# A change to a kernel

A Trainium2 kernel in Tile for eight cores. Each change is traced through the code before it is run; then its result is given, and at the end why.

## The inputs

From the reference program:

~~~python
kernel_name = 'mk_sandwich_d1_jaxref_r8_27681c'
~~~

The reference program's inputs, by name, type and shape, before any split over the cores:

~~~text
L0_attn_x: bfloat16 [16, 256, 256]
L0_attn_wq_codes: bfloat16 [256, 2048]
L0_attn_wq_scales: bfloat16 [8, 2048]
L0_attn_bq: bfloat16 [2048]
L0_attn_wk_codes: bfloat16 [256, 2048]
L0_attn_wk_scales: bfloat16 [8, 2048]
L0_attn_bk: bfloat16 [2048]
L0_attn_wv_codes: bfloat16 [256, 2048]
L0_attn_wv_scales: bfloat16 [8, 2048]
L0_attn_bv: bfloat16 [2048]
L0_attn_wo_codes: bfloat16 [2048, 256]
L0_attn_wo_scales: bfloat16 [64, 256]
L0_attn_bo: bfloat16 [256]
L0_ffn_gate_weight: bfloat16 [64, 256]
L0_ffn_Wg: bfloat16 [64, 176, 256]
L0_ffn_Wu: bfloat16 [64, 176, 256]
L0_ffn_Wd: bfloat16 [64, 256, 176]
L0_ffn_Sg: bfloat16 [352, 256]
L0_ffn_Su: bfloat16 [352, 256]
L0_ffn_Sd: bfloat16 [256, 352]
~~~

## The kernel

This version passes the check below.

~~~python
import math
import concourse.bass as bass
from concourse import mybir
from concourse.libnrt import PhysicalAddress
from concourse.masks import make_identity
from concourse.replica_groups import get_dma_mask_from_physical, logical_to_physical_core_id
FP = mybir.dt.float32
BF = mybir.dt.bfloat16
U32 = mybir.dt.uint32
I32 = mybir.dt.int32
I16 = mybir.dt.int16
ALU = mybir.AluOpType
ACT = mybir.ActivationFunctionType
AX = mybir.AxisListType
PSUM = bass.MemoryType.PSUM
DRAM = bass.MemoryType.DRAM
RG = [list(range(8))]
NH = 16
def route_to_rank0(tc, cc, sem, dst, src):
    for arm in tc.SwitchCoreId([mybir.EngineType.Pool]):
        rank = arm.logical % 8
        base = arm.logical - rank
        phys = [logical_to_physical_core_id(base + r, arm.node_id_4) for r in range(8)]
        masks = [get_dma_mask_from_physical(phys[r], phys[0]) for r in range(1, 8)]
        if rank:
            to = PhysicalAddress.from_phys(phys[0])
            cc.remote_dma(dst[:, rank - 1], src, remote_sem=sem, pid=to.pnc, routing_id=to.rid, dma_engine_mask=masks[rank - 1])
        else:
            cc.wait_inc(sem, sum(bin(m).count("1") for m in masks), acquire=[dst])
EPS = 1e-5
def input_shard_spec():
    a = ("core_a", "core_b", "hbm")
    return {
        "L0_ffn_Wg": (a, None, None),
        "L0_ffn_Wu": (a, None, None),
        "L0_ffn_Wd": (a, None, None),
    }
def kernel(tc, ins, outs):
    nc = tc.nc
    out = outs[0]
    pid = nc.partition_id()
    V, S, G, T = nc.vector, nc.scalar, nc.gpsimd, nc.tensor
    dma = nc.sync.dma_start
    x = ins["L0_attn_x"]
    SCALE = 1.0 / math.sqrt(128.0)
    with (
        tc.sbuf_pool(name="per", bufs=1) as per,
        tc.tile_pool(name="wk", bufs=2) as wk,
        tc.tile_pool(name="dr", bufs=1, space=DRAM) as dr,
    ):
        raw_cm = tc.tile_pool(name="raw", bufs=1, side="right")
        raw = raw_cm.__enter__()
        pa_cm = tc.tile_pool(name="pa", bufs=1)
        pa = pa_cm.__enter__()
        ps_cm = tc.tile_pool(name="ps", bufs=2, space=PSUM)
        ps = ps_cm.__enter__()
        def psg(shape, dt=FP, name="g"):
            return ps.tile(shape, dt, tag="g", bufs=3, name=name)
        def pss(shape, dt=FP, name="s"):
            return ps.tile(shape, dt, tag="s", bufs=2, name=name)
        xt = per.tile([128, 4, 256], BF, name="xt")
        for i2 in range(2):
            dma(
                out=xt[:, 2 * i2 : 2 * i2 + 2, :],
                in_=x[bass.ds(pid + 8 * i2, 1)].rearrange("b (t p) d -> p (b t) d", p=128),
            )
        wqkv = {n: [] for n in "qkv"}
        scq = {n: [] for n in "qkv"}
        braw = per.tile([48, 128], BF, name="braw")
        for hg in range(4):
            cs = slice(hg * 512, hg * 512 + 512)
            for n in "qkv":
                w = pa.tile([128, 2, 512], BF, name=f"w{n}{hg}")
                sc = pa.tile([128, 512], BF, tag="sc", bufs=12, name="sc")
                q = nc.scalar.dma_start if hg == 0 and n != "v" else dma
                q(out=w[:], in_=ins[f"L0_attn_w{n}_codes"].rearrange("(p k) f -> p k f", k=2)[:, :, cs])
                sv = ins[f"L0_attn_w{n}_scales"][:, cs]
                (nc.scalar.dma_start if hg == 0 and n == "q" else dma)(out=sc[:], in_=sv.unsqueeze(1).to_broadcast([8, 16, 512]))
                wqkv[n].append(w)
                scq[n].append(sc)
            if hg == 0:
                for i, n in enumerate("qkv"):
                    dma(out=braw[16 * i : 16 * i + 16], in_=ins[f"L0_attn_b{n}"].rearrange("(h d) -> h d", d=128))
        wo = per.tile([128, 16, 256], BF, name="wo")
        dma(out=wo[:], in_=ins["L0_attn_wo_codes"].rearrange("(k p) f -> p k f", p=128))
        sv = ins["L0_attn_wo_scales"].rearrange("(k b) f -> b k f", b=4)
        wosc = pa.tile([128, 16, 256], BF, name="wosc")
        for b in range(4):
            dma(out=wosc[32 * b : 32 * b + 32], in_=sv[b : b + 1].to_broadcast([32, 16, 256]))
        bo = per.tile([1, 256], BF, name="bo")
        dma(out=bo[:], in_=ins["L0_attn_bo"].rearrange("(o f) -> o f", o=1))
        gwr = per.tile([64, 256], BF, name="gwr")
        dma(out=gwr[:], in_=ins["L0_ffn_gate_weight"][:, :])
        sgr = raw.tile([88, 4, 256], BF, name="sgr")
        sur = raw.tile([88, 4, 256], BF, name="sur")
        sdr = raw.tile([128, 2, 352], BF, name="sdr")
        dma(out=sgr[:], in_=ins["L0_ffn_Sg"].rearrange("(k p) f -> p k f", p=88))
        dma(out=sur[:], in_=ins["L0_ffn_Su"].rearrange("(k p) f -> p k f", p=88))
        dma(out=sdr[:], in_=ins["L0_ffn_Sd"].rearrange("(k p) f -> p k f", p=128))
        wgr = raw.tile([88, 16, 256], BF, name="wgr")
        wur = raw.tile([88, 16, 256], BF, name="wur")
        wdr = raw.tile([128, 16, 176], BF, name="wdr")
        dma(out=wgr[:], in_=ins["L0_ffn_Wg"].rearrange("e (k p) f -> p (e k) f", p=88))
        dma(out=wur[:], in_=ins["L0_ffn_Wu"].rearrange("e (k p) f -> p (e k) f", p=88))
        dma(out=wdr[:], in_=ins["L0_ffn_Wd"].rearrange("e (k p) f -> p (e k) f", p=128))
        def rstd_of(mv, n, name):
            r = wk.tile([128, n], FP, tag="rstd", name=name)
            V.tensor_scalar(r[:], mv[:, :, 1], EPS, None, ALU.add)
            G.tensor_tensor(r[:], r[:], mhalf[:, 0:n], ALU.pow)
            return r
        def normed(dst, src, mv, r):
            nm = wk.tile([128, 1], FP, tag="nm", name="nm")
            V.scalar_tensor_tensor(nm[:], mv[:, 1, 0:1], -1.0, r[:, 1:2], ALU.mult, ALU.mult)
            S.activation(dst[:, 1, :], src[:, 1, :], ACT.Identity, bias=nm[:], scale=r[:, 1:2])
            V.tensor_scalar(dst[:, 0, :], src[:, 0, :], mv[:, 0, 0:1], r[:, 0:1], ALU.subtract, ALU.mult)
        def stats(mv, i, src):
            st = wk.tile([128, 6], FP, tag="bst", bufs=4, name="bst")
            V.bn_stats(st[:], src)
            V.bn_aggr(mv[:, i, :], st[:])
        def deq(n, hg, eng):
            w = wqkv[n][hg]
            eng.tensor_tensor(w[:], w[:], scq[n][hg][:].unsqueeze(1).to_broadcast([128, 2, 512]), ALU.mult)
        ms = tc.manual_schedule()
        ms.__enter__()
        mhalf = per.tile([128, 4], FP, name="mhalf")
        G.memset(mhalf[:], -0.5)
        ident = per.tile([128, 128], BF, name="ident")
        make_identity(nc, ident[:])
        xn = per.tile([128, 4, 256], BF, name="xn")
        xT = per.tile([128, 2, 512], BF, name="xT")
        mvx = []
        for b in range(2):
            mv0 = wk.tile([128, 2, 2], FP, tag="mv", name="mv0")
            for tt in range(2):
                stats(mv0, tt, xt[:, 2 * b + tt, :])
            mvx.append((mv0, rstd_of(mv0, 2, "r0")))
        deq("q", 0, V)
        for b in range(2):
            mv0, r0 = mvx[b]
            pt = psg([128, 2, 256], BF, name="xTp")
            for tt in range(2):
                t = 2 * b + tt
                V.tensor_scalar(xn[:, t, :], xt[:, t, :], mv0[:, tt, 0:1], r0[:, tt : tt + 1], ALU.subtract, ALU.mult)
                for k in range(2):
                    T.transpose(pt[:, k, tt * 128 : tt * 128 + 128], xn[:, t, :].rearrange("p (c k) -> p k c", k=2)[:, k, :], ident[:])
            S.copy(xT[:, :, b * 256 : b * 256 + 256], pt[:])
            if b == 0:
                deq("k", 0, V)
                bqk = per.tile([128, 48], FP, name="bqk")
                bt = psg([128, 48], BF, name="bTp")
                T.transpose(bt[:], braw[:], ident[0:48, 0:48])
                V.tensor_copy(bqk[:], bt[:])
                deq("v", 0, V)
        bvT = per.tile([128, 16], BF, name="bvT")
        V.tensor_copy(bvT[:], bqk[:, 32:48])
        for hg in range(1, 4):
            deq("v", hg, G)
        identf = ones = tri = onesE = pcol_i = pcol = colE = colJ = row_i = row = selE = sel = HM = colH = selX = hi_pos = row0 = ioH = ioL = jq = gtab = gown = cf = coef = allx = yd = zz = A2 = None
        def const_side():
            nonlocal identf, ones, tri, onesE, pcol_i, pcol, colE, colJ, row_i, row, selE, sel, HM, colH, selX, hi_pos, row0, ioH, ioL, jq, gtab, gown, cf, coef, allx, yd, zz, A2
            identf = per.tile([128, 128], FP, name="identf")
            make_identity(nc, identf[:])
            ones = per.tile([128, 128], BF, name="ones")
            G.memset(ones[:], 1.0)
            yield
            tri = per.tile([128, 128], BF, name="tri")
            G.affine_select(out=tri[:], in_=ones[:], pattern=[[1, 128]], compare_op=ALU.is_ge, fill=0.0, base=0, channel_multiplier=-1)
            onesE = per.tile([128, 63], BF, name="onesE")
            G.memset(onesE[:], 0.0)
            yield
            G.memset(onesE[:, 31:32], 1.0)
            pcol_i = per.tile([128, 1], I32, name="pcol_i")
            G.iota(pcol_i[:], pattern=[[0, 1]], base=0, channel_multiplier=1)
            pcol = per.tile([128, 1], FP, name="pcol")
            yield
            G.tensor_copy(pcol[:], pcol_i[:])
            def fiota(name, shape, pattern, base=0, dt=FP, rr=None, **kw):
                t = per.tile(shape, dt, name=name)
                G.iota(t[:] if rr is None else t[:].rearrange(rr, **kw), pattern=pattern, base=base, channel_multiplier=0, allow_small_or_imprecise_dtypes=True)
                return t
            colE = fiota("colE", [128, 128], [[0, 16], [1, 8]], rr="p (q e) -> p q e", e=8)
            colJ = fiota("colJ", [128, 128], [[1, 16], [0, 8]], rr="p (q e) -> p q e", e=8)
            row_i = per.tile([128, 2], I32, name="row_i")
            yield
            V.tensor_scalar(row_i[:, 0:1], pcol_i[:], 7, None, ALU.bitwise_and)
            V.tensor_scalar(row_i[:, 1:2], pcol_i[:], 3, None, ALU.logical_shift_right)
            row = per.tile([128, 2], FP, name="row")
            G.tensor_copy(row[:], row_i[:])
            yield
            selE = per.tile([128, 128], BF, name="selE")
            V.tensor_scalar(selE[:], colE[:], row[:, 0:1], None, ALU.is_equal)
            sel = per.tile([128, 128], BF, name="sel")
            V.scalar_tensor_tensor(sel[:], colJ[:], row[:, 1:2], selE[:], ALU.is_gt, ALU.mult)
            yield
            HM = per.tile([96, 12, 8], BF, name="HM")
            colH = fiota("colH", [96, 96], [[1, 12], [0, 8]], rr="p (q e) -> p q e", e=8)
            V.tensor_scalar(HM[:].rearrange("p a b -> p (a b)"), colH[:], row[0:96, 1:2], None, ALU.is_equal)
            yield
            selX = per.tile([96, 8, 8], BF, name="selX")
            V.tensor_copy(selX[:], selE[0:96, 0:8].unsqueeze(1).to_broadcast([96, 8, 8]))
            hi_pos = per.tile([96, 1], FP, name="hi_pos")
            V.tensor_scalar(hi_pos[:], row[0:96, 1:2], 0.5, None, ALU.is_gt)
            yield
            V.tensor_scalar(selX[:, 0, :], selX[:, 0, :], hi_pos[:], None, ALU.mult)
            row0 = per.tile([96, 1], FP, name="row0")
            V.tensor_scalar(row0[:], pcol[0:96], 0.5, None, ALU.is_lt)
            ioH = fiota("ioH", [128, 96], [[1, 12], [0, 8]], dt=I16, rr="p (q e) -> p q e", e=8)
            yield
            ioL = fiota("ioL", [128, 64], [[1, 8], [0, 8]], dt=I16, rr="p (q e) -> p q e", e=8)
            jq = [fiota(f"jq{hb}", [128, 16, 64], [[128, 16], [0, 64]], base=128 + 2048 * hb, dt=BF) for hb in range(2)]
            gtab = fiota("gtab", [32, 8, 4], [[2, 8], [16, 2], [1, 2]], rr="p r (a b) -> p r a b", b=2)
            gown = per.tile([32, 4], FP, name="gown")
            V.tensor_copy(gown[:].rearrange("p (o f) -> p o f", o=1), gtab[:, bass.ds(pid, 1), :])
            yield
            cf = per.tile([32, 4], BF, name="cf")
            V.tensor_scalar(cf[:], gown[:], pcol[0:32], None, ALU.is_gt)
            coef = per.tile([32, 4, 128], BF, name="coef")
            G.tensor_copy(coef[:], cf[:].unsqueeze(2).to_broadcast([32, 4, 128]))
            yield
            allx = dr.tile([4224, 320], BF, name="allx")
            yd = [dr.tile([4224, 256], BF, name=f"yd{c}") for c in range(2)]
            zz = per.tile([128, 320], BF, name="zz")
            G.memset(zz[:], 0.0)
            yield
            dma(out=allx[0:128, :], in_=zz[:])
            [dma(out=y[:].rearrange("(a p) f -> p a f", p=128), in_=zz[:, 0:256].unsqueeze(1).to_broadcast([128, 33, 256])) for y in yd]
            A2 = per.tile([8, 96], FP, name="A2")
            G.memset(A2[:], 0.0)
            yield
        oT = per.tile([128, NH, 512], BF, name="oT")
        qk_t = {}
        v_t = {}
        on_t = {}
        vvs = [pa.tile([128, 2, 4, 132], BF, name=f"vv{i}") for i in range(3)]
        for vv in vvs:
            V.memset(vv[:, :, :, 128:129], 1.0)
        def qk_head(b, hg, j):
            if j == 0:
                qk_t[b, hg] = pa.tile([128, 2, 4, 256], BF, tag="qk", bufs=3, name="qk")
            h = hg * 4 + j
            p = psg([128, 2, 256])
            for i, n in enumerate("qk"):
                for k in range(2):
                    T.matmul(p[:, i, :], wqkv[n][hg][:, k, j * 128 : j * 128 + 128], xT[:, k, b * 256 : b * 256 + 256], start=(k == 0), stop=(k == 1))
            for i in range(2):
                if i == 1 and j % 2 == 1:
                    V.tensor_scalar(qk_t[b, hg][:, i, j, :], p[:, i, :], bqk[:, 16 * i + h : 16 * i + h + 1], None, ALU.add)
                else:
                    S.activation(qk_t[b, hg][:, i, j, :], p[:, i, :], ACT.Identity, bias=bqk[:, 16 * i + h : 16 * i + h + 1])
        def v_tile(b, hg, tt):
            if tt == 0:
                v_t[b, hg] = vvs[(b * 4 + hg) % 3]
            t = 2 * b + tt
            p = psg([128, 512])
            for k in range(2):
                T.matmul(p[:], xT[:, k, t * 128 : t * 128 + 128], wqkv["v"][hg][:, k, :], start=(k == 0), stop=(k == 1))
            V.tensor_copy(v_t[b, hg][:, tt, :, 0:128], p[:].rearrange("p (h d) -> p h d", d=128))
        def qkv(b, hg):
            return [lambda j=j: qk_head(b, hg, j) for j in range(4)] + [lambda tt=tt: v_tile(b, hg, tt) for tt in range(2)]
        def scores(b, hg, jp):
            pT = pa.tile([128, 2, 2, 256], BF, tag="pT", bufs=3, name="pT")
            qk = qk_t[b, hg]
            for jj in range(2):
                sp = pss([128, 2, 256], name="sp")
                for kt in range(2):
                    T.matmul(sp[:, kt, :], qk[:, 1, jp * 2 + jj, kt * 128 : kt * 128 + 128], qk[:, 0, jp * 2 + jj, :], start=True, stop=True)
                S.activation(pT[:, jj], sp[:], ACT.Exp, scale=SCALE)
            return pT
        def av(b, hg, jp, pT, qt):
            vt = v_t[b, hg]
            if jp == 0 and qt == 0:
                on_t[b, hg] = wk.tile([128, 2, 4, 128], BF, tag="on", bufs=2, name="on")
            on = on_t[b, hg]
            op = ps.tile([128, 2, 129], FP, tag="o", bufs=2, name="op")
            for jj in range(2):
                for kt in range(2):
                    T.matmul(op[:, jj, :], pT[:, jj, kt, qt * 128 : qt * 128 + 128], vt[:, kt, jp * 2 + jj, 0:129], start=(kt == 0), stop=(kt == 1))
            rec = wk.tile([128, 2, 1], FP, tag="rec", bufs=4, name="rec")
            V.reciprocal(rec[:], op[:, :, 128:129])
            V.tensor_tensor(on[:, qt, jp * 2 : jp * 2 + 2, :], op[:, :, 0:128], rec[:].to_broadcast([128, 2, 128]), ALU.mult)
        def otr(b, hg):
            on = on_t[b, hg]
            for qt in range(2):
                tp = psg([128, 4, 128], BF, name="oTp")
                for j in range(4):
                    T.transpose(tp[:, j, :], on[:, qt, j, :], ident[:])
                c0 = b * 256 + qt * 128
                (S.copy if qt == 0 else V.tensor_copy)(oT[:, hg * 4 : hg * 4 + 4, c0 : c0 + 128], tp[:])
        zrow = per.tile([1, 512], BF, name="zrow")
        V.memset(zrow[:], 0.0)
        bo2 = per.tile([1, 2, 2, 256], BF, name="bo2")
        def out_bias():
            pb_ = psg([1, 256], name="bvo")
            for h in range(NH):
                T.matmul(pb_[:], bvT[:, h : h + 1], wo[:, h, :], start=(h == 0), stop=(h == NH - 1))
            bf = wk.tile([1, 2, 256], FP, tag="bf", bufs=1, name="bf")
            V.tensor_tensor(bf[:, 0, :], pb_[:], bo[:], ALU.add)
            V.tensor_copy(bo2[:, 0, 0, :], bf[:, 0, :])
            V.tensor_tensor(bf[:, 1, :], bf[:, 0, :], bo2[:, 0, 0, :], ALU.subtract)
            V.tensor_copy(bo2[:, 1, 0, :], bf[:, 1, :])
            V.tensor_copy(bo2[:, :, 1, :], bo2[:, :, 0, :])
        ap_t = {}
        def oproj(b, h0, h1):
            if h0 == 0:
                ap_t[b] = ps.tile([128, 2, 256], FP, tag="ap", bufs=1, name="ap")
                T.matmul(ap_t[b][:].rearrange("p a f -> p (a f)"), ones[0:1, :], zrow[:], start=True, stop=False)
            for h in range(h0, h1):
                for tt in range(2):
                    t = 2 * b + tt
                    T.matmul(ap_t[b][:, tt, :], oT[:, h, t * 128 : t * 128 + 128], wo[:, h, :], start=False, stop=False)
            if h1 == NH:
                for i in range(2):
                    T.matmul(ap_t[b][:].rearrange("p a f -> p (a f)"), ones[0:1, :], bo2[:, i].rearrange("p a f -> p (a f)"), start=False, stop=(i == 1))
        x1 = per.tile([128, 4, 256], FP, name="x1")
        xw = per.tile([128, 4, 320], BF, name="xw")
        xbT = per.tile([128, 2, 512], BF, name="xbT")
        mask = per.tile([128, 4, 64], BF, name="mask")
        wts = per.tile([128, 4, 64], FP, name="wts")
        gT = per.tile([128, 2, 64], FP, name="gT")
        mall = [per.tile([128, 8, 128], BF, name=f"mall{b}") for b in range(2)]
        def gate_weights():
            gst = wk.tile([64, 6], FP, tag="gst", name="gst")
            V.bn_stats(gst[:], gwr[:])
            gmv = wk.tile([64, 2], FP, tag="gmv", name="gmv")
            V.bn_aggr(gmv[:], gst[:])
            gwc = wk.tile([64, 256], FP, tag="gwc", bufs=1, name="gwc")
            V.tensor_scalar(gwc[:], gwr[:], gmv[:, 0:1], None, ALU.subtract)
            yield
            pt = psg([128, 2, 64], FP, name="gTp")
            for k in range(2):
                T.transpose(pt[:, k, :], gwc[:, k * 128 : k * 128 + 128], identf[0:64, 0:64])
            S.copy(gT[:], pt[:])
        def post(b):
            t0 = 2 * b
            ts = slice(t0, t0 + 2)
            p = ap_t[b]
            mv = wk.tile([128, 2, 2], FP, tag="mv", name="mv")
            for tt in range(2):
                stats(mv, tt, p[:, tt, :])
            r = rstd_of(mv, 2, "ra")
            yield
            normed(x1[:, ts, :], p, mv, r)
            for tt in range(2):
                V.tensor_add(x1[:, t0 + tt, :], x1[:, t0 + tt, :], xt[:, t0 + tt, :])
            yield
            xfT = wk.tile([128, 2, 256], FP, tag="xfT", bufs=1, name="xfT")
            pt = psg([128, 2, 256], FP, name="x1Tp")
            for k in range(2):
                for tt in range(2):
                    T.transpose(pt[:, k, tt * 128 : tt * 128 + 128], x1[:, t0 + tt, k * 128 : k * 128 + 128], identf[:])
            S.copy(xfT[:], pt[:])
            yield
            mv2 = wk.tile([128, 2, 2], FP, tag="mv2", name="mv2")
            for tt in range(2):
                stats(mv2, tt, x1[:, t0 + tt, :])
            r2 = rstd_of(mv2, 2, "rb")
            yield
            lg = psg([128, 2, 64], name="lg")
            for tt in range(2):
                for k in range(2):
                    T.matmul(lg[:, tt, :], xfT[:, k, tt * 128 : tt * 128 + 128], gT[:, k, :], start=(k == 0), stop=(k == 1))
            nmx = wk.tile([128, 2], FP, tag="nmx", name="nmx")
            V.tensor_reduce(nmx[:], lg[:], AX.X, ALU.max, negate=True)
            V.tensor_tensor(nmx[:], nmx[:], r2[:], ALU.mult)
            yield
            ex = wk.tile([128, 2, 64], FP, tag="ex", name="ex")
            sm = wk.tile([128, 2], FP, tag="sm", name="sm")
            for tt in range(2):
                S.activation(ex[:, tt, :], lg[:, tt, :], ACT.Exp, bias=nmx[:, tt : tt + 1], scale=r2[:, tt : tt + 1], accum_out=sm[:, tt : tt + 1])
            yield
            gm = wk.tile([128, 2, 8], FP, tag="gm", name="gm")
            V.tensor_reduce(gm[:], ex[:].rearrange("p t (g e) -> p t g e", e=8), AX.X, ALU.max)
            gs = wk.tile([128, 2, 8], FP, tag="gs", name="gs")
            gk = wk.tile([128, 2, 8], FP, tag="gk", name="gk")
            for tt in range(2):
                V.max(gs[:, tt, :], gm[:, tt, :])
            V.tensor_tensor(gk[:], gm[:], gs[:, :, 2:3].to_broadcast([128, 2, 8]), ALU.is_ge)
            em = wk.tile([128, 2, 64], FP, tag="em", name="em")
            V.tensor_tensor(
                em[:].rearrange("p t (g e) -> p t g e", e=8), ex[:].rearrange("p t (g e) -> p t g e", e=8),
                gk[:].unsqueeze(3).to_broadcast([128, 2, 8, 8]), ALU.mult,
            )
            es = wk.tile([128, 2, 8], FP, tag="es", name="es")
            for tt in range(2):
                V.max(es[:, tt, :], em[:, tt, :])
            V.tensor_tensor(mask[:, ts, :], em[:], es[:, :, 5:6].to_broadcast([128, 2, 64]), ALU.is_ge)
            with tc.collective(replica_groups=RG, shared_outs=[mall[b][:]], sems=1) as cc:
                (rsem,) = cc.sems
                inc = cc.remote_dma_broadcast_einops(mall[b][:], mask[:, ts, :].rearrange("p t e -> p (t e)"), remote_sem=rsem, repeat="R p f -> S p R f")
                cc.wait_inc(rsem, inc, acquire=[mall[b][:]])
            rs = wk.tile([128, 2], FP, tag="rs", name="rs")
            V.reciprocal(rs[:], sm[:])
            V.tensor_tensor(wts[:, ts, :], ex[:], mask[:, ts, :], ALU.mult)
            V.tensor_tensor(wts[:, ts, :], wts[:, ts, :], rs[:].unsqueeze(2).to_broadcast([128, 2, 64]), ALU.mult)
            V.tensor_copy(xw[:, ts, 256:320], wts[:, ts, :])
            for tt in range(2):
                V.tensor_scalar(xw[:, t0 + tt, 0:256], x1[:, t0 + tt, :], mv2[:, tt, 0:1], r2[:, tt : tt + 1], ALU.subtract, ALU.mult)
            ax = allx[128 + b * 2048 : 128 + b * 2048 + 2048, :].rearrange("(r i p) f -> r i p f", r=8, i=2)
            with tc.collective(replica_groups=RG, shared_outs=[ax], sems=1) as cc:
                (rsem,) = cc.sems
                inc = cc.remote_dma_broadcast_einops(ax, xw[:, ts, :], remote_sem=rsem, repeat="R p i f -> S R i p f")
                cc.wait_inc(rsem, inc, acquire=[ax])
            yield
            pt = psg([128, 2, 256], BF, name="xbTp")
            for k in range(2):
                for tt in range(2):
                    T.transpose(pt[:, k, tt * 128 : tt * 128 + 128], xw[:, t0 + tt, k * 128 : k * 128 + 128], ident[:])
            S.copy(xbT[:, :, b * 256 : b * 256 + 256], pt[:])
            yield
        totB = [per.tile([128, 128], BF, name=f"totB{hb}") for hb in range(2)]
        A = [per.tile([96, 2, 12, 8], BF, name=f"A{hb}") for hb in range(2)]
        lv = [per.tile([128, 8], FP, name=f"lv{hb}") for hb in range(2)]
        def route(hb):
            m8 = wk.tile([128, 16, 8], BF, name="m8", tag="m8", bufs=1)
            V.tensor_copy(m8[:], mall[hb][:].rearrange("p r (i e) -> p (r i) e", e=64)[:, :, bass.ds(pid * 8, 8)])
            m8f = m8[:].rearrange("p q e -> p (q e)")
            pp = psg([128, 128], name="totp")
            T.matmul(pp[:], m8f, ones[:], start=True, stop=True)
            V.tensor_copy(totB[hb][:], pp[:])
            yield
            pos = psg([128, 128], name="pos")
            T.matmul(pos[:], tri[:], m8f, start=True, stop=False)
            if hb == 1:
                T.matmul(pos[:], totB[0][:], selE[:], start=False, stop=False)
            T.matmul(pos[:], totB[hb][:], sel[:], start=False, stop=True)
            yield
            code = wk.tile([128, 3, 128], I16, name="code", tag="code", bufs=1)
            V.tensor_tensor(code[:, 0, :], pos[:], m8f, ALU.mult)
            V.tensor_scalar(code[:, 1, :], code[:, 0, :], 3, None, ALU.logical_shift_right)
            V.tensor_scalar(code[:, 2, :], code[:, 0, :], 7, None, ALU.bitwise_and)
            yield
            H = wk.tile([128, 16, 12, 8], BF, name="H", tag="H", bufs=1)
            L = wk.tile([128, 16, 2, 64], BF, name="L", tag="L", bufs=1)
            Lo = wk.tile([128, 16, 64], BF, name="Lo", tag="Lo", bufs=1)
            V.tensor_tensor(
                Lo[:].rearrange("p q (l e) -> p q l e", e=8),
                code[:, 2, :].rearrange("p (q e) -> p q e", e=8).unsqueeze(2).to_broadcast([128, 16, 8, 8]),
                ioL[:].rearrange("p (h e) -> p h e", e=8).unsqueeze(1).to_broadcast([128, 16, 8, 8]), ALU.is_equal,
            )
            yield
            V.tensor_tensor(
                H[:], code[:, 1, :].rearrange("p (q e) -> p q e", e=8).unsqueeze(2).to_broadcast([128, 16, 12, 8]),
                ioH[:].rearrange("p (h e) -> p h e", e=8).unsqueeze(1).to_broadcast([128, 16, 12, 8]), ALU.is_equal,
            )
            V.tensor_scalar(L[:, :, 0, :], Lo[:], pcol[:], None, ALU.mult)
            V.tensor_tensor(L[:, :, 1, :], jq[hb][:], Lo[:], ALU.mult)
            yield
            tk = psg([96, 2, 64], name="tk")
            for q in range(16):
                T.matmul(
                    tk[:].rearrange("p a b -> p (a b)"), H[:, q].rearrange("p a b -> p (a b)"), L[:, q].rearrange("p a b -> p (a b)"),
                    start=(q == 0), stop=(q == 15),
                )
            yield
            mq = wk.tile([128, 16, 8], FP, name="mq", tag="mq", bufs=1)
            V.tensor_tensor(mq[:], m8[:], jq[hb][:, :, 0:8], ALU.mult)
            V.tensor_reduce(lv[hb][:], mq[:].rearrange("p q e -> p e q"), AX.X, ALU.max)
            tkm = wk.tile([96, 2, 8, 8], FP, name="tkm", tag="tkm", bufs=1)
            V.tensor_tensor(
                tkm[:], tk[:].rearrange("p a (l e) -> p a l e", e=8),
                selX[:].unsqueeze(1).to_broadcast([96, 2, 8, 8]), ALU.mult,
            )
            tr = wk.tile([96, 2, 8], FP, name="tr", tag="tr")
            V.tensor_reduce(tr[:], tkm[:], AX.X, ALU.add)
            V.tensor_tensor(
                A[hb][:], tr[:].unsqueeze(2).to_broadcast([96, 2, 12, 8]),
                HM[:].unsqueeze(1).to_broadcast([96, 2, 12, 8]), ALU.mult,
            )
            yield
        units = [(b, hg, jp) for b in range(2) for hg in range(4) for jp in range(2)]
        order = [(b, hg) for b in range(2) for hg in range(4)]
        pTs = {}
        side = []
        def advance(n=1):
            for _ in range(n):
                while side:
                    try:
                        next(side[0])
                        break
                    except StopIteration:
                        side.pop(0)
        def side0():
            for n, _ in enumerate(post(0)):
                yield
                if n in (0, 1, 3, 6):
                    yield
        for i, f in enumerate(qkv(0, 0)):
            f()
            if i == 1:
                deq("q", 1, V)
            if i == 3:
                deq("k", 1, V)
        side.append(const_side())
        todo = []
        for u in range(18):
            if u < 16:
                b, hg, jp = units[u]
                if jp == 0:
                    n = u // 2 + 1
                    todo = qkv(*order[n]) if n < 8 else []
                pTs[u] = scores(b, hg, jp)
                if todo:
                    todo[0 if jp == 0 else 2]()
                    todo[4 + jp]()
            if u >= 3 and u % 2 == 1:
                otr(*order[(u - 3) // 2])
            advance()
            if 1 <= u < 17:
                av(*units[u - 1], pTs[u - 1], 0)
            if u < 16 and todo:
                todo[1 if jp == 0 else 3]()
            if 1 <= u < 17:
                av(*units[u - 1], pTs[u - 1], 1)
            if u >= 3 and u % 2 == 1:
                ob_, ohg = order[(u - 3) // 2]
                oproj(ob_, 4 * ohg, 4 * ohg + 4)
            if u in (0, 2):
                deq("q", u // 2 + 2, V)
                deq("k", u // 2 + 2, V)
            if 2 <= u < 6:
                c = u - 2
                V.tensor_tensor(wo[:, 4 * c : 4 * c + 4], wo[:, 4 * c : 4 * c + 4], wosc[:, 4 * c : 4 * c + 4], ALU.mult)
            if u == 6:
                out_bias()
            if u == 7:
                gws = gate_weights()
                next(gws)
            if u == 8:
                next(gws, None)
            if u == 9:
                advance(100)
                side.append(side0())
            advance()
            if u in (2, 3):
                advance(2)
            if u == 16:
                advance(100)
                r0 = route(0)
                next(r0)
                next(r0)
                next(r0)
        tbl = per.tile([1, 1], FP, name="tbl")
        V.memset(tbl[:], 0.0)
        p1 = post(1)
        next(p1)
        pa_cm.__exit__(None, None, None)
        pb_cm = tc.tile_pool(name="pb", bufs=1, reuse_waits="tile")
        pb = pb_cm.__enter__()
        wgT = pb.tile([128, 8, 2, 176], BF, name="wgT")
        wuT = pb.tile([128, 8, 2, 176], BF, name="wuT")
        wdT = pb.tile([88, 8, 2, 256], BF, name="wdT")
        sgT = pb.tile([128, 2, 352], BF, name="sgT")
        suT = pb.tile([128, 2, 352], BF, name="suT")
        sdT = pb.tile([88, 4, 256], BF, name="sdT")
        def fill_gu(raw, dst, e):
            pt = pss([128, 2, 2, 176], BF, name="wTp")
            for ee in range(2):
                for k in range(2):
                    for m in range(2):
                        T.transpose(pt[:, ee, k, m * 88 : m * 88 + 88], raw[:, (e + ee) * 2 + m, k * 128 : k * 128 + 128], ident[0:88, 0:88])
            S.copy(dst[:, e : e + 2], pt[:])
        def fill_d(e):
            pt = pss([88, 2, 2, 256], BF, name="wdTp")
            for ee in range(2):
                for m in range(2):
                    for k in range(2):
                        T.transpose(pt[:, ee, m, k * 128 : k * 128 + 128], wdr[:, (e + ee) * 2 + k, m * 88 : m * 88 + 88], ident[:])
            S.copy(wdT[:, e : e + 2], pt[:])
        def fill_s(raw, dst):
            pt = pss([128, 2, 352], BF, name="sTp")
            for k in range(2):
                for m in range(4):
                    T.transpose(pt[:, k, m * 88 : m * 88 + 88], raw[:, m, k * 128 : k * 128 + 128], ident[0:88, 0:88])
            S.copy(dst[:], pt[:])
        def fill_sd():
            pt = pss([88, 4, 256], BF, name="sdTp")
            for m in range(4):
                for k in range(2):
                    T.transpose(pt[:, m, k * 128 : k * 128 + 128], sdr[:, k, m * 88 : m * 88 + 88], ident[:])
            S.copy(sdT[:], pt[:])
        hs = pb.tile([88, 4, 512], BF, name="hs")
        def fill_shared(m):
            gp = pss([88, 512], name="sgp")
            up = pss([88, 512], name="sup")
            for dst, w in ((gp, sgT), (up, suT)):
                for k in range(2):
                    T.matmul(dst[:], w[:, k, m * 88 : m * 88 + 88], xbT[:, k, :], start=(k == 0), stop=(k == 1))
            sg = pb.tile([88, 512], FP, tag="ssg", name="ssg", bufs=2)
            S.activation(sg[:], gp[:], ACT.Silu)
            V.tensor_tensor(hs[:, m, :], sg[:], up[:], ALU.mult)
        fills = [lambda e=e, r=r, d=d: fill_gu(r, d, e) for e in range(0, 8, 2) for r, d in ((wgr, wgT), (wur, wuT))]
        fills += [lambda: fill_s(sgr, sgT), lambda: fill_s(sur, suT)]
        fills += [lambda e=e: fill_d(e) for e in range(0, 8, 2)] + [fill_sd]
        def fill(n):
            for _ in range(n):
                if fills:
                    fills.pop(0)()
        def shared_all():
            for m in range(4):
                fill_shared(m)
        def totals():
            tq = pss([32, 64], name="tq")
            for q in range(32):
                hb, j = q // 16, q % 16
                mq = mall[hb][:].rearrange("p r (i e) -> p (r i) e", e=64)
                T.matmul(tq[:], onesE[:, 31 - q : 63 - q], mq[:, j, :], start=(q == 0), stop=(q == 31))
            tqs = pb.tile([32, 64], BF, name="tqs")
            V.tensor_copy(tqs[:], tq[:])
            return tqs
        woT = pb.tile([64, 512], BF, name="woT")
        def overflow(tqs):
            po = pss([128, 4, 64], name="po")
            for t in range(4):
                T.matmul(po[:, t, :], coef[:, t, :], tqs[:], start=True, stop=False)
                T.matmul(po[:, t, :], tri[:], mask[:, t, :], start=False, stop=True)
            wov = pb.tile([128, 4, 64], BF, name="wov")
            V.scalar_tensor_tensor(wov[:].rearrange("p t e -> p (t e)"), po[:].rearrange("p t e -> p (t e)"), 95.5, wts[:].rearrange("p t e -> p (t e)"), ALU.is_gt, ALU.mult)
            pt = pss([64, 512], BF, name="woTp")
            for t in range(4):
                T.transpose(pt[:, t * 128 : t * 128 + 128], wov[:, t, :], ident[:])
            S.copy(woT[:], pt[:])
        next(r0)
        next(r0)
        fill(2)
        next(p1)
        next(r0)
        next(p1)
        fill(1)
        next(p1)
        for _ in r0:
            pass
        next(p1)
        next(p1)
        S.activation(tbl[:], tbl[:], ACT.Silu)
        fill(3)
        next(p1)
        fill(2)
        r1 = route(1)
        next(r1)
        next(r1)
        next(p1)
        fill(1)
        next(r1)
        next(r1)
        next(r1)
        fill(3)
        for _ in r1:
            pass
        fill(1)
        nE = psg([8, 1], name="nEp")
        T.matmul(nE[:], selE[:, 0:8], totB[0][:, 0:1], start=True, stop=False)
        T.matmul(nE[:], selE[:, 0:8], totB[1][:, 0:1], start=False, stop=True)
        V.tensor_max(lv[0][:], lv[0][:], lv[1][:])
        V.tensor_scalar(lv[0][:], lv[0][:], pcol[:], None, ALU.add)
        lvT = psg([8, 128], name="lvT")
        T.transpose(lvT[:], lv[0][:], identf[:])
        lm = pb.tile([8, 1], FP, name="lm")
        V.tensor_reduce(lm[:], lvT[:], AX.X, ALU.max)
        V.scalar_tensor_tensor(A2[:, 0:1], nE[:], 95.5, lm[:], ALU.is_gt, ALU.mult)
        ixp = psg([96, 2, 8], name="ixp")
        for g in range(2):
            for hb in range(2):
                for a in range(2):
                    T.matmul(ixp[:, g, :], A[hb][:, a].rearrange("p a b -> p (a b)"), selE[0:96, 0:8], start=(hb == 0 and a == 0), stop=(g == 0 and hb == 1 and a == 1))
        T.matmul(ixp[:, 1, :], A2[:], identf[0:8, 0:8], start=False, stop=True)
        e1 = pb.tile([96, 16], FP, name="e1")
        ixf = ixp[:].rearrange("p a b -> p (a b)")
        V.scalar_tensor_tensor(e1[:], ixf, 0.5, pcol[0:96].to_broadcast([96, 16]), ALU.is_lt, ALU.mult)
        idx = pb.tile([96, 2, 8], U32, name="idx")
        V.tensor_tensor(idx[:].rearrange("p a b -> p (a b)"), ixf, e1[:], ALU.add)
        lt = pb.tile([64, 256], BF, name="lt")
        gts = []
        for e in range(8):
            gt = pb.tile([96, 320], BF, tag="gt", bufs=8, name="gt")
            G.indirect_dma_start(out=gt[:], out_offset=None, in_=allx[:], in_offset=bass.IndirectOffsetOnAxis(ap=idx[:, 1, e : e + 1], axis=0), bounds_check=4223, oob_is_err=False)
            gts.append(gt)
        fill(20)
        raw_cm.__exit__(None, None, None)
        pl_cm = tc.tile_pool(name="pl", bufs=1, reuse_waits="tile", side="right")
        pl = pl_cm.__enter__()
        tqs = totals()
        ob = pb.tile([96, 8, 256], BF, name="ob")
        wt8 = pb.tile([96, 8], FP, name="wt8")
        chain = [0, 1, 0, 1, 0, 1, 1, 1]
        xeTs, acs = {}, {}
        def exp_in(e):
            pt = psg([128, 2, 96], BF, name="geT")
            for k in range(2):
                T.transpose(pt[:, k, :], gts[e][:, k * 128 : k * 128 + 128], ident[0:96, 0:96])
            xeTs[e] = pb.tile([128, 2, 96], BF, tag="xeT", bufs=3, name="xeT")
            V.tensor_copy(xeTs[e][:], pt[:])
            V.tensor_scalar(wt8[:, e : e + 1], gts[e][:, 256:320].rearrange("p (g j) -> p g j", j=8)[:, bass.ds(pid, 1), e], row0[:], None, ALU.max)
        def exp_mid(e):
            gu = pss([88, 2, 2, 96], name="gu")
            for a, w in ((0, wgT), (1, wuT)):
                for m in range(2):
                    for k in range(2):
                        T.matmul(gu[:, a, m, :], w[:, e, k, m * 88 : m * 88 + 88], xeTs[e][:, k, :], start=(k == 0), stop=(k == 1))
            sg = pb.tile([88, 2, 96], FP, tag="sg", bufs=3, name="sg")
            S.activation(sg[:], gu[:, 0], ACT.Silu)
            acs[e] = pb.tile([88, 2, 96], BF, tag="ac", bufs=3, name="ac")
            V.tensor_tensor(acs[e][:], sg[:], gu[:, 1], ALU.mult)
        def exp_out(e):
            dp = psg([96, 256], name="dp")
            for m in range(2):
                T.matmul(dp[:], acs[e][:, m, :], wdT[:, e, m, :], start=(m == 0), stop=(m == 1))
            S.activation(ob[:, e, :], dp[:], ACT.Copy, scale=wt8[:, e : e + 1])
            G.indirect_dma_start(out=yd[chain[e]][:], out_offset=bass.IndirectOffsetOnAxis(ap=idx[:, 0, e : e + 1], axis=0), in_=ob[:, e, :], in_offset=None, bounds_check=4223, compute_op=ALU.add)
        ya = [[pb.tile([128, 8, 2, 256], BF, name=f"ya{c}{i2}") for i2 in range(2)] for c in range(2)]
        def push(cc, sem, c, i2):
            ysrc = yd[c][128 + i2 * 2048 : 128 + i2 * 2048 + 2048, :].rearrange("(s i p) f -> s i p f", s=8, i=2)
            return cc.remote_dma_broadcast_einops(ya[c][i2][:], ysrc, remote_sem=sem, rearrange="R S i p f -> S p R i f")
        def exchange(c, halves):
            with tc.collective(replica_groups=RG, shared_outs=[ya[c][i2][:] for i2 in halves], sems=1) as cc:
                (rsem,) = cc.sems
                inc = sum(push(cc, rsem, c, i2) for i2 in halves)
                cc.wait_inc(rsem, inc, acquire=[ya[c][i2][:] for i2 in halves])
        for i in range(10):
            if i < 8:
                exp_in(i)
            if 1 <= i < 9:
                exp_mid(i - 1)
            if i >= 2:
                exp_out(i - 2)
            if i == 7:
                exchange(0, (0, 1))
        shared_all()
        overflow(tqs)
        with tc.collective(replica_groups=RG, shared_outs=[lt[:]], sems=1) as cc:
            (rsem,) = cc.sems
            inc = cc.remote_dma_broadcast_einops(lt[:], ob[0:1, :, :], remote_sem=rsem, repeat="R p e f -> S (R e) (p f)")
            cc.wait_inc(rsem, inc, acquire=[lt[:]])
        yps = []
        for i2 in range(2):
            yp = ps.tile([128, 2, 256], FP, tag="o", bufs=2, name="yp")
            yps.append(yp)
            T.matmul(yp[:].rearrange("p a b -> p (a b)"), ones[0:1, :], zrow[:], start=True, stop=False)
            for tt in range(2):
                t = 2 * i2 + tt
                for m in range(4):
                    T.matmul(yp[:, tt, :], hs[:, m, t * 128 : t * 128 + 128], sdT[:, m, :], start=False, stop=False)
        res = pb.tile([128, 4, 256], BF, name="res")
        allr = [pl.tile([128, 7, 2, 256], BF, name=f"allr{i2}") for i2 in range(2)]
        for a in allr:
            V.memset(a[:], 0.0)
        with tc.collective(replica_groups=RG, shared_outs=[*(a[:] for a in allr), *(a[:] for a in ya[1])], sems=4) as cc:
            for i2 in range(2):
                inc = push(cc, cc.sems[2 + i2], 1, i2)
                cc.wait_inc(cc.sems[2 + i2], inc, acquire=[ya[1][i2][:]])
            for i2 in range(2):
                yp = yps[i2]
                for tt in range(2):
                    t = 2 * i2 + tt
                    T.matmul(yp[:, tt, :], woT[:, t * 128 : t * 128 + 128], lt[:], start=False, stop=False)
                for c in range(2):
                    for rr in range(8):
                        T.matmul(yp[:].rearrange("p a f -> p (a f)"), ident[:], ya[c][i2][:, rr].rearrange("p a f -> p (a f)"), start=False, stop=(c == 1 and rr == 7))
                mv = wk.tile([128, 2, 2], FP, tag="mv", name="mvy")
                for tt in range(2):
                    stats(mv, tt, yp[:, tt, :])
                r = rstd_of(mv, 2, "ry")
                yn = pb.tile([128, 2, 256], FP, tag="yn", name="yn", bufs=2)
                normed(yn[:], yp, mv, r)
                for tt in range(2):
                    t = 2 * i2 + tt
                    V.tensor_add(res[:, t, :], yn[:, tt, :], x1[:, t, :])
                ar = allr[i2][:]
                for hf in range(2):
                    dma(out=out[8 * i2, hf * 128 : hf * 128 + 128, :], in_=res[:, 2 * i2 + hf, :])
                route_to_rank0(tc, cc, cc.sems[i2], ar, res[:, 2 * i2 : 2 * i2 + 2, :])
                for hf in range(2):
                    dma(out=out[8 * i2 + 1 : 8 * i2 + 8, hf * 128 : hf * 128 + 128, :].rearrange("r p d -> p r d"), in_=ar[:, :, hf, :])
        ms.__exit__(None, None, None)
        ps_cm.__exit__(None, None, None)
        pl_cm.__exit__(None, None, None)
        pb_cm.__exit__(None, None, None)
~~~

## The check

Each version is built for the chip and then run in the instruction-level simulator with its race detector on. The run must end, and the outputs must be finite and agree with the reference within bounds. A version can fail by a data race, a semaphore race, a deadlock, NaN or inf, wrong values, a read of memory that it has not written, or a refusal by the build. The simulator fills memory that was never written with NaN and refuses most reads of bytes that still belong to an earlier tile. Tile gives a tile its slot at its first write; tiles of one tag take their slots in the order in which the code first writes them, while other ready work may be reordered; a deadlock over slots is found when the kernel is built. The race detector takes semaphore waits and drains, with what follows from them, as order. Queue order serves between TensorE's matmuls and transposes, except in the row-tile case below; on another engine it does not order a compute instruction's write after an earlier compute instruction's read, whatever the distance. It also counts as data races, when nothing orders them, two engines on one PSUM bank and 32-partition quadrant, reads included; two matmuls from different row tiles of one tiling mode into one bank and quadrant; and two Pool instructions in which different Q7 cores both read or both write the same 16 partitions, the cores being counted from each operand's start partition. A wait on an engine's compute instruction covers its earlier compute instructions. Most reads of SBUF or PSUM bytes last written under another tensor's name are refused, padding included.

## Change 1, to the kernel above

~~~diff
--- before.py
+++ after.py
@@ -275,9 +275,70 @@
             for jj in range(2):
                 for kt in range(2):
                     T.matmul(op[:, jj, :], pT[:, jj, kt, qt * 128 : qt * 128 + 128], vt[:, kt, jp * 2 + jj, 0:129], start=(kt == 0), stop=(kt == 1))
-            rec = wk.tile([128, 2, 1], FP, tag="rec", bufs=4, name="rec")
-            V.reciprocal(rec[:], op[:, :, 128:129])
-            V.tensor_tensor(on[:, qt, jp * 2 : jp * 2 + 2, :], op[:, :, 0:128], rec[:].to_broadcast([128, 2, 128]), ALU.mult)
+            rec = recs[b][:, (hg * 2 + jp) * 2 + qt]
+            V.reciprocal(rec, op[:, :, 128:129])
+            V.tensor_tensor(on[:, qt, jp * 2 : jp * 2 + 2, :], op[:, :, 0:128], rec.to_broadcast([128, 2, 128]), ALU.mult)
+        recs = [per.tile([128, 16, 2, 1], FP, name=f"recs{b}") for b in range(2)]
+        def row_sums_safe(b):
+            rv = recs[b][:].rearrange("p u j o -> p (u j o)")
+            lo = wk.tile([128, 32], FP, tag="glo", bufs=1, name="glo")
+            V.tensor_scalar(lo[:], rv, 1e25, None, ALU.is_lt)
+            okb = wk.tile([128, 32], BF, tag="gok", bufs=1, name="gok")
+            V.scalar_tensor_tensor(okb[:], rv, 1e-30, lo[:], ALU.is_gt, ALU.mult)
+            op = psg([1, 32], name="okp")
+            T.matmul(op[:], ones[:, 0:1], okb[:], start=True, stop=True)
+            okn = wk.tile([1, 1], FP, tag="gokn", bufs=1, name="gokn")
+            V.tensor_reduce(okn[:], op[:], AX.X, ALU.add)
+            oki = per.tile([1, 1], I32, name=f"oki{b}")
+            V.tensor_copy(oki[:], okn[:])
+            return oki
+        def redo(b, oki):
+            ok = nc.values_load(oki[0:1, 0:1], engines=GE, min_val=0, max_val=4096)
+            with tc.If(ok != 4096):
+                cb = slice(b * 256, b * 256 + 256)
+                for h in range(NH):
+                    hg, hs_ = h // 4, slice((h % 4) * 128, (h % 4) * 128 + 128)
+                    qkf = pa.tile([128, 2, 256], BF, tag="qkf", bufs=1, name="qkf")
+                    vf = pa.tile([128, 2, 132], BF, tag="vf", bufs=1, name="vf")
+                    V.memset(vf[:, :, 128:129], 1.0)
+                    p = pss([128, 2, 256], name="qkfp")
+                    for i, n in enumerate("qk"):
+                        for k in range(2):
+                            T.matmul(p[:, i, :], wqkv[n][hg][:, k, hs_], xT[:, k, cb], start=(k == 0), stop=(k == 1))
+                    for i in range(2):
+                        V.tensor_scalar(qkf[:, i, :], p[:, i, :], bqk[:, 16 * i + h : 16 * i + h + 1], None, ALU.add)
+                    p = pss([128, 2, 128], name="vfp")
+                    for kt in range(2):
+                        c0 = b * 256 + kt * 128
+                        for k in range(2):
+                            T.matmul(p[:, kt, :], xT[:, k, c0 : c0 + 128], wqkv["v"][hg][:, k, hs_], start=(k == 0), stop=(k == 1))
+                    V.tensor_copy(vf[:, :, 0:128], p[:])
+                    for qt in range(2):
+                        sp = pss([128, 256], name="sf")
+                        T.matmul(sp[:], qkf[:, 0, qt * 128 : qt * 128 + 128], qkf[:, 1, :], start=True, stop=True)
+                        nm = pa.tile([128, 2], FP, tag="nmf", bufs=1, name="nmf")
+                        V.tensor_reduce(nm[:, 0:1], sp[:], AX.X, ALU.max)
+                        V.tensor_scalar(nm[:, 1:2], nm[:, 0:1], -SCALE, None, ALU.mult)
+                        pf = pa.tile([128, 256], BF, tag="pf", bufs=1, name="pf")
+                        S.activation(pf[:], sp[:], ACT.Exp, scale=SCALE, bias=nm[:, 1:2])
+                        pp = pss([128, 2, 128], BF, name="pfp")
+                        for kt in range(2):
+                            T.transpose(pp[:, kt, :], pf[:, kt * 128 : kt * 128 + 128], ident[:])
+                        pfT = pa.tile([128, 2, 128], BF, tag="pfT", bufs=1, name="pfT")
+                        V.tensor_copy(pfT[:], pp[:])
+                        op = pss([128, 129], name="of")
+                        for kt in range(2):
+                            T.matmul(op[:], pfT[:, kt, :], vf[:, kt, 0:129], start=(kt == 0), stop=(kt == 1))
+                        rec = pa.tile([128, 1], FP, tag="recf", bufs=1, name="recf")
+                        V.reciprocal(rec[:], op[:, 128:129])
+                        onf = pa.tile([128, 128], BF, tag="onf", bufs=1, name="onf")
+                        V.tensor_scalar(onf[:], op[:, 0:128], rec[:], None, ALU.mult)
+                        tp = pss([128, 128], BF, name="oTf")
+                        T.transpose(tp[:], onf[:], ident[:])
+                        c0 = b * 256 + qt * 128
+                        V.tensor_copy(oT[:, h, c0 : c0 + 128], tp[:])
+                oproj(b, 0, NH)
+        GE = (mybir.EngineType.PE, mybir.EngineType.Activation, mybir.EngineType.DVE)
         def otr(b, hg):
             on = on_t[b, hg]
             for qt in range(2):
@@ -302,7 +363,8 @@
         ap_t = {}
         def oproj(b, h0, h1):
             if h0 == 0:
-                ap_t[b] = ps.tile([128, 2, 256], FP, tag="ap", bufs=1, name="ap")
+                if b not in ap_t:
+                    ap_t[b] = ps.tile([128, 2, 256], FP, tag="ap", bufs=1, name="ap")
                 T.matmul(ap_t[b][:].rearrange("p a f -> p (a f)"), ones[0:1, :], zrow[:], start=True, stop=False)
             for h in range(h0, h1):
                 for tt in range(2):
@@ -529,6 +591,9 @@
                 next(gws, None)
             if u == 9:
                 advance(100)
+                oki0 = row_sums_safe(0)
+            if u == 10:
+                redo(0, oki0)
                 side.append(side0())
             advance()
             if u in (2, 3):
@@ -539,6 +604,9 @@
                 next(r0)
                 next(r0)
                 next(r0)
+            if u == 16:
+                oki1 = row_sums_safe(1)
+        redo(1, oki1)
         tbl = per.tile([1, 1], FP, name="tbl")
         V.memset(tbl[:], 0.0)
         p1 = post(1)
~~~

### Trace

1. The hunks in order.
 - `av`: the `wk` tag `rec` gives way to `recs[b]`, two `per` tiles [128,16,2,1] FP.
 - `row_sums_safe`: adds `glo`, `gok`, `gokn`, a psum tile of tag `g`, and `oki{b}` in `per`.
 - `redo`: a conditional block using tag `s`, seven new `pa` tags with `bufs=1`, `oT`, and `ap_t[b]` through `oproj`.
 - `GE`: a tuple of three engines.
 - `oproj`: allocates `ap` only if `b not in ap_t`.
 - Loop: a check at u=9; `redo(0)` and `side.append(side0())` at u=10; a check at u=16; `redo(1)` after the loop.

2. `recs` indices. `(hg * 2 + jp) * 2 + qt` runs from 0 to (3*2+1)*2+1 = 15, inside 16. The slice is [128,2,1], the shape that `op[:, :, 128:129]` has, and `rec.to_broadcast([128, 2, 128])` has the old operand's shape. `recs` is assigned after `def av` but before the loop calls it, so the closure finds it. The same holds for `GE`.

3. Is every byte of `recs[0]` written before `row_sums_safe(0)`? At trip u, `av` handles `units[u - 1]`. Batch 0 is units 0 to 7, so u=8 writes the last one. The check at u=9 reads 32 columns, all written. For batch 1, `av(*units[15])` runs at u=16, ahead of `oki1 = row_sums_safe(1)` in that trip. `ones` comes from `const_side`, which `advance(100)` finishes just before the u=9 check. No unwritten read arises.

4. Check arithmetic. `lo` is 1.0 or 0.0, and `okb` multiplies it by the `is_gt` result. The matmul has K=128, lhsT [128,1], rhs [128,32] and out [1,32], which fits one bank. The DVE reduction over 32 values of at most 128 gives 4096 when all are good, exact in FP32. Reciprocals of ordinary row sums of 256 exponentials lie far inside (1e-30, 1e25), and the printed version already runs softmax without a maximum on these inputs. `ok != 4096` is therefore false on every core, so the body is built but not executed.

5. Operand legality in the body, since it is still built. It uses only T, V and S, matching `GE`. Every DVE instruction reads at most one PSUM tensor: `p[:, i, :]`, `sp[:]`, `op[:, 0:128]`, with pointer scalars in SBUF. BF transposes write BF PSUM tiles. `qkfp` is 512 fp32, exactly one bank; `of` is 129 fp32. `vf[:, :, 128:129]` is set to 1.0 and 0:128 copied, so 0:129 is fully written before use. `wqkv` q and k groups are all scaled by u=2. Nothing is illegal.

6. Space. The new `pa` tags total about 1024+528+8+512+512+4+256, under 3 KiB. `per` grows by a few hundred bytes. Rough sums of 60 KiB `per`, 23 `wk`, 71 `pa` and 27 `raw` are near 180 KiB while `pa` is open; with `pb`, about 86, in its place before `raw` closes they are near 197, still under 208. PSUM tags are unchanged: 3+2+2+1 = 8 banks.

7. Slots of `s` inside the block. At u=10 before `redo`, `sp` tiles from `scores` have already been consumed by their `S.activation`. In the body each `s` tile is read before two more are needed: `qkfp`, `vfp`, `sf`, `pfp`, `of`, `oTf`, one live at a time. The `bufs=1` `pa` tags are likewise read before the next head writes them. No cycle exists there.

8. `ap`, one buffer. Does moving `side.append(side0())` from u=9 to u=10 change who comes first? Before: the end of u=9 ran `post(0)` part 1 (stats), u=10 early consumed the extra yield, and the end of u=10 ran part 2 with `normed(x1[:, ts, :], p, mv, r)`, the last read of `ap_t[0]`. Then u=11 wrote `ap_t[1]`. After: part 1 is at the end of u=10, u=11 early takes the extra yield, u=11 runs `oproj(1, 0, 4)`, which first writes `ap_t[1]`, and only the end of u=11 runs `normed`. The new tile's first write now precedes, in the code, the old tile's last read.

9. Is that a cycle? The matmul into `ap_t[1]` waits for release of `ap_t[0]`, hence for `normed`. That needs stats (V), pow (Pool), `nm` (V), an activation (S) and a `tensor_scalar` (V). V work ahead of it at u=11 is the `otr` copy and both `av` calls, whose matmuls come earlier on the TensorE queue than `oproj(1, 0, 4)`. S work ahead is the Exp of `scores`, `qk_head` and the `otr` copy, also fed by earlier matmuls. Pool holds nothing that depends on that `oproj`. With each engine's order kept, TensorE stalls, the other three proceed, the slot frees and TensorE resumes. There is no cycle per engine. Only a builder that, under `tc.manual_schedule()`, refuses to schedule V or S work past a blocked TensorE instruction would report a deadlock. The printed lines do not show that; other ready work may pass a blocked tile.

10. Later shift of `post(0)`. Parts run: 3 at end u=12, 4 at u=13 early, 5 (`lg`) at u=14 early, 6 at end u=14, 7 at u=15 early, 8 at u=16 early. Between `lg` and its last read no `g` tile is written, as `todo` is empty at u=14. `advance(100)` at u=16 precedes `route(0)`, so `mall[0]` has its broadcast traced first.

11. `redo(1, oki1)` after u=17. `oproj(1, 12, 16)` runs at u=17 and `post(1)` starts after `redo`, so the rewrite of `ap_t[1]` would fall between write and read. `if b not in ap_t` keeps the tile's name. The skipped branch leaves the valid accumulation.

12. Order around the skipped block. After it, TensorE reuses `s` banks whose last traced accessor lies in the branch. The earlier ACT reads must still be waited for when the branch is skipped. The branch is scheduled as one unit and its waits are generated; how they are placed is not printed, and the Trainium skill does not say.

13. Weighing. Arithmetic, shapes, space and first writes close. The riskiest new access is the first write of `ap_t[1]` ahead of the `normed` read. It closes through the `normed` chain of V, Pool and S, which needs no matmul behind the stalled one. A deadlock reported at build over `ap` is the main residual risk. The forecast is a pass, with little margin.

Verdict before the run: it passes the check (chance of passing: 56 in 100).

### Result

The version passed the check.

## Why change 1 passed

A near version deadlocked:

~~~text
concourse.bass_interp.DeadlockException: Deadlock detected!
Tile qk_982 (needed by I-981, BassTileConditionalBlock from kernel.py::297) is waiting for a slot of tag 'qk' (without tag= or offset=, a tile's tag is its name) of pool 'pa' (bufs=3); only 2 of that tag's slots are held (by qk_816, qk_936), but this control-flow block can't start until as many are free as its body uses.
If the tiles on a line above must be live at the same time, raise bufs= for their tag or give some of them another tag.
Core 0, ins I-1795, InstBNStats from kernel.py::118 deadlocked waiting for instruction I-1789, InstMatmult from kernel.py::357 to complete in instruction I-1795
[cut]
~~~

From that version to this one:

~~~diff
--- before.py
+++ after.py
@@ -296,31 +296,46 @@
             ok = nc.values_load(oki[0:1, 0:1], engines=GE, min_val=0, max_val=4096)
             with tc.If(ok != 4096):
-                for hg in range(4):
-                    for f in qkv(b, hg):
-                        f()
-                    on = wk.tile([128, 2, 4, 128], BF, tag="on", bufs=2, name="on")
-                    on_t[b, hg] = on
-                    qk, vt = qk_t[b, hg], v_t[b, hg]
-                    for j in range(4):
-                        for qt in range(2):
-                            sp = pss([128, 256], name="sq")
-                            T.matmul(sp[:], qk[:, 0, j, qt * 128 : qt * 128 + 128], qk[:, 1, j, :], start=True, stop=True)
-                            nm = wk.tile([128, 1], FP, tag="nmq", name="nmq")
-                            V.tensor_reduce(nm[:], sp[:], AX.X, ALU.max, negate=True)
-                            V.tensor_scalar(nm[:], nm[:], SCALE, None, ALU.mult)
-                            P = wk.tile([128, 256], BF, tag="Pq", name="Pq")
-                            S.activation(P[:], sp[:], ACT.Exp, scale=SCALE, bias=nm[:])
-                            pp = psg([128, 2, 128], BF, name="PTp")
-                            for kt in range(2):
-                                T.transpose(pp[:, kt, :], P[:, kt * 128 : kt * 128 + 128], ident[:])
-                            PT = wk.tile([128, 2, 128], BF, tag="PTq", name="PTq")
-                            V.tensor_copy(PT[:], pp[:])
-                            op = ps.tile([128, 129], FP, tag="o", bufs=2, name="opq")
-                            for kt in range(2):
-                                T.matmul(op[:], PT[:, kt, :], vt[:, kt, j, 0:129], start=(kt == 0), stop=(kt == 1))
-                            rec = wk.tile([128, 1], FP, tag="recq", name="recq")
-                            V.reciprocal(rec[:], op[:, 128:129])
-                            V.tensor_scalar(on[:, qt, j, :], op[:, 0:128], rec[:], None, ALU.mult)
-                    otr(b, hg)
+                cb = slice(b * 256, b * 256 + 256)
+                for h in range(NH):
+                    hg, hs_ = h // 4, slice((h % 4) * 128, (h % 4) * 128 + 128)
+                    qkf = pa.tile([128, 2, 256], BF, tag="qkf", bufs=1, name="qkf")
+                    vf = pa.tile([128, 2, 132], BF, tag="vf", bufs=1, name="vf")
+                    V.memset(vf[:, :, 128:129], 1.0)
+                    p = pss([128, 2, 256], name="qkfp")
+                    for i, n in enumerate("qk"):
+                        for k in range(2):
+                            T.matmul(p[:, i, :], wqkv[n][hg][:, k, hs_], xT[:, k, cb], start=(k == 0), stop=(k == 1))
+                    for i in range(2):
+                        V.tensor_scalar(qkf[:, i, :], p[:, i, :], bqk[:, 16 * i + h : 16 * i + h + 1], None, ALU.add)
+                    p = pss([128, 2, 128], name="vfp")
+                    for kt in range(2):
+                        c0 = b * 256 + kt * 128
+                        for k in range(2):
+                            T.matmul(p[:, kt, :], xT[:, k, c0 : c0 + 128], wqkv["v"][hg][:, k, hs_], start=(k == 0), stop=(k == 1))
+                    V.tensor_copy(vf[:, :, 0:128], p[:])
+                    for qt in range(2):
+                        sp = pss([128, 256], name="sf")
+                        T.matmul(sp[:], qkf[:, 0, qt * 128 : qt * 128 + 128], qkf[:, 1, :], start=True, stop=True)
+                        nm = pa.tile([128, 2], FP, tag="nmf", bufs=1, name="nmf")
+                        V.tensor_reduce(nm[:, 0:1], sp[:], AX.X, ALU.max)
+                        V.tensor_scalar(nm[:, 1:2], nm[:, 0:1], -SCALE, None, ALU.mult)
+                        pf = pa.tile([128, 256], BF, tag="pf", bufs=1, name="pf")
+                        S.activation(pf[:], sp[:], ACT.Exp, scale=SCALE, bias=nm[:, 1:2])
+                        pp = pss([128, 2, 128], BF, name="pfp")
+                        for kt in range(2):
+                            T.transpose(pp[:, kt, :], pf[:, kt * 128 : kt * 128 + 128], ident[:])
+                        pfT = pa.tile([128, 2, 128], BF, tag="pfT", bufs=1, name="pfT")
+                        V.tensor_copy(pfT[:], pp[:])
+                        op = pss([128, 129], name="of")
+                        for kt in range(2):
+                            T.matmul(op[:], pfT[:, kt, :], vf[:, kt, 0:129], start=(kt == 0), stop=(kt == 1))
+                        rec = pa.tile([128, 1], FP, tag="recf", bufs=1, name="recf")
+                        V.reciprocal(rec[:], op[:, 128:129])
+                        onf = pa.tile([128, 128], BF, tag="onf", bufs=1, name="onf")
+                        V.tensor_scalar(onf[:], op[:, 0:128], rec[:], None, ALU.mult)
+                        tp = pss([128, 128], BF, name="oTf")
+                        T.transpose(tp[:], onf[:], ident[:])
+                        c0 = b * 256 + qt * 128
+                        V.tensor_copy(oT[:, h, c0 : c0 + 128], tp[:])
                 oproj(b, 0, NH)
         GE = (mybir.EngineType.PE, mybir.EngineType.Activation, mybir.EngineType.DVE)
~~~

The place most likely to break was slot space when the block opens. The near version's message states the rule: a control-flow block "can't start until as many are free as its body uses". Its body called `qkv(b, hg)` for four `hg`, and each `qk_head` with j = 0 takes a new `qk` tile from a tag with `bufs=3`.

At the end of u=10 the tag's two held slots (`qk_816`, `qk_936`) are likely (1,1), which `scores` still reads at u=11, and (1,2), which `qkv(*order[6])` is filling. Those uses come after the block, so the slots could not free first. I-1795, the BNStats, waits for matmul I-1789, likely in the block's `oproj`.

This version's body keeps `qkf`, `vf`, `nmf`, `pf`, `pfT`, `recf` and `onf` in `pa` tags of their own. It writes `oT` directly, so neither `qkv` nor `otr` runs inside.

The one rotating tag left is `s`. Both `sp` tiles of u=10 were read by `S.activation(pT[:, jj], sp[:], ACT.Exp, scale=SCALE)` before `redo`, and none is written after u=15, before the second block. `if b not in ap_t` keeps the inner `oproj` from asking for an `ap` slot.

On a chip. No chip run of this version is shown, and a pass in the simulator leaves that open.

The trace in hindsight. The forecast was right. Step 7 decided it in part: it shows the outside `sp` tiles consumed and the `pa` tags, which step 1 calls new, read before the next head writes them, but it never states the block-entry rule, and step 13 ranks the `ap` order as the main risk instead.

False words:
- Step 3, "which `advance(100)` finishes just before the u=9 check": `const_side` has 13 yields, and the 14th advance, late in u=4, exhausts it.
- Step 9, V work "is the `otr` copy and both `av` calls": u=11 also has the `v_tile` copy and the `qk_head` j=3 add, both ahead of `oproj`.

The pass settles, at the build, the `ap` order of step 9 and, in the simulator, the waits around the block of step 12, both partly guessed. Step 4's untaken branch rests on inputs whose values are not printed.

To carry over. When a change puts pool tiles inside a Tile conditional, count per tag the slots its body uses against those still held by tiles whose later uses come after the block.
